# A change to a kernel

A Trainium2 kernel in raw Bass. Each change is traced through the code before it is run; then its result is given, and at the end why.

## The inputs

From the reference program:

~~~python
kernel_name = 'mk_perceiver_d1_seqx_r4_0cb857'
~~~

The reference program's inputs, by name, type and shape:

~~~text
x: float32 [128, 32, 256]
ctx_1024: float32 [128, 257, 256]
L0_xattn_Wq: float32 [256, 256]
L0_xattn_Wkv: float32 [256, 512]
L0_attn_Wq: float32 [256, 256]
L0_attn_Wk: float32 [256, 256]
L0_attn_Wv: float32 [256, 256]
L0_ffn_W1: float32 [256, 64]
L0_ffn_b1: float32 [64]
L0_ffn_W2: float32 [64, 8]
L0_ffn_b2: float32 [8]
L0_ffn_Wa: float32 [8, 256, 1024]
L0_ffn_Wb: float32 [8, 1024, 256]
~~~

## The kernel

This version passes the check below. Parts that the changes do not touch are left out, as marked.

~~~python
from contextlib import ExitStack
import concourse.bass as bass
from concourse import mybir
F32 = mybir.dt.float32
I32 = mybir.dt.int32
ALU = mybir.AluOpType
ACT = mybir.ActivationFunctionType
AX = mybir.AxisListType
ds = bass.ds
P = 128
B, T, D = 128, 32, 256
KEYS = 257
DC = D // P
GB = P // T
NG = B // GB
NR = 4
EPS = 1e-5
SCALE = 1.0 / 16.0
# ... lines 19 to 24 left out
PAD = SLOTS * T
def wait_for(eng, sem, count):
    if isinstance(count, int) and count <= 0:
        return
    eng.wait_ge(sem, count)
def wait_alone(eng, sem, count, seen):
    if isinstance(count, int) and count <= 0:
# ... lines 32 to 34 left out
def constants(nc, new, m):
    m.ident = new.sb("ident", [P, P])
    m.ones = new.sb("ones", [P, P])
    m.batch_mask = new.sb("batch_mask", [P, GB])
    m.time_mask = new.sb("time_mask", [P, T])
# ... lines 40 to 44 left out
    def build(pool):
        step = m.const_step
# ... lines 47 to 50 left out
        done(pool.memset(m.ident[:, :], 0.0))
        pool.affine_select(out=m.ident[:, :], in_=m.ident[:, :], compare_op=ALU.not_equal, fill=1.0,
# ... lines 53 to 55 left out
        done(pool.memset(m.batch_mask[:, :], 1.0))
        done(pool.affine_select(out=m.batch_mask[:, :], in_=m.batch_mask[:, :], compare_op=ALU.is_ge,
                                fill=0.0, base=0, pattern=[[-T, GB]], channel_multiplier=1))
        pool.affine_select(out=m.batch_mask[:, :], in_=m.batch_mask[:, :], compare_op=ALU.is_ge,
                           fill=0.0, base=T - 1, pattern=[[T, GB]], channel_multiplier=-1).then_inc(m.made, 1)
        done(pool.memset(m.time_mask[:, :], 0.0))
        for j in range(GB):
            last = pool.affine_select(out=m.time_mask[:, :], in_=m.time_mask[:, :], compare_op=ALU.not_equal,
                                      fill=1.0, base=-T * j, pattern=[[-1, T]], channel_multiplier=1)
            if j < GB - 1:
# ... lines 66 to 70 left out
def attention(nc, new, m, psum, x, context, w):
    sb, sem = new.sb, new.sem
    ring = lambda name, shape, n=2: [sb(f"{name}{i}", shape) for i in range(n)]
    ident, x_all, ret_q = m.ident, m.x_all, m.ret_q
    ctx_rows = ring("ctx_rows", [P, GB, 2, D], NR)
    ctx_last = ring("ctx_last", [GB, D], NR)
    ctxT = ring("ctxT", [P, GB, DC, KEYS])
    xn = ring("xn", [P, D])
    xnT = ring("xnT_a", [P, DC, P])
    qT = ring("qT", [P, DC, P])
    probs = ring("probs", [P, KEYS])
    last_p = ring("last_p", [P, GB])
    pT = ring("pT", [P, 2, P])
    last_pT = ring("last_pT", [GB, P])
    pv = ring("pv", [P, D])
    pvT = ring("pvT", [P, DC, P])
    xn2 = ring("xn2", [P, D])
    xn2T = ring("xn2T", [P, DC, P])
    ev = ring("ev", [P, T])
    vprod, var_eps = sb("vprod", [P, D]), sb("var_eps", [P, 1])
    bn6a, bn2a, rstd_a = ring("bn6a", [P, 6]), ring("bn2a", [P, 2]), ring("rstd_a", [P, 1])
    bn6b, bn2b, rstd_b = ring("bn6b", [P, 6]), ring("bn2b", [P, 2]), ring("rstd_b", [P, 1])
    mx, nmx, rowsum, rinv, vs = (ring(n, [P, 1]) for n in ("mx", "nmx", "rowsum", "rinv", "vs"))
    x_wq, x_wkv = sb("x_wq", [P, DC, D]), sb("x_wkv", [P, DC, 2 * D])
    a_wq, a_wv = sb("a_wq", [P, DC, D]), sb("a_wv", [P, DC, D])
    w_T = ring("w_T", [P, 2, D], 3)
    qk = sb("qk", [P, DC, D])
    wv_sum = sb("wv_sum", [P, D])
# ... lines 99 to 107 stand in the diff
    psU = psum[7][0:T, 0:D]
    w_in, x_first, x_rest = sem("w_in"), sem("x_first"), sem("x_rest")
    ctx_in = [sem(f"ctx_in{r}") for r in range(NR)]
    wT_done, wT_copied, w_product, w_product_copied = (
        sem(n) for n in ("wT_done", "wT_copied", "w_product", "w_product_copied"))
    seen, pool_seen = m.seen, m.pool_seen
    eps_a, eps_b = sem("eps_a"), sem("eps_b")
    st_a, ag_a, rs_a, st_b, ag_b, rs_b, mx_done, rinv_done, vs_done = (
        sem(n) for n in ("st_a", "ag_a", "rs_a", "st_b", "ag_b", "rs_b", "mx_done", "rinv_done", "vs_done"))
    xn_ready, xn_turned, xnT_ready, q_done, qT_ready = (
        sem(n) for n in ("xn_ready", "xn_turned", "xnT_ready", "q_done", "qT_ready"))
    ctx_turned = [sem(f"ctx_turned{j}") for j in range(GB)]
    ctxT_ready = [sem(f"ctxT_ready{j}") for j in range(GB)]
    last_turned, lastT_ready = sem("last_turned"), sem("lastT_ready")
    s_done, nmx_ready, p_ready, lp_ready, p_turned, pT_ready, lpT_ready = (
        sem(n) for n in ("s_done", "nmx_ready", "p_ready", "lp_ready", "p_turned", "pT_ready", "lpT_ready"))
    pv_done, pv_ready, pv_turned, pvT_ready, y_done, x2_ready = (
        sem(n) for n in ("pv_done", "pv_ready", "pv_turned", "pvT_ready", "y_done", "x2_ready"))
    xn2_ready, xn2_turned, xn2T_ready, r_done, r_copied, ev_ready, u_done = (
        sem(n) for n in ("xn2_ready", "xn2_turned", "xn2T_ready", "r_done", "r_copied", "ev_ready", "u_done"))
    m.psU = psU
    W_LOADS = 5
    X_CHUNKS = 8
    XC = NG // X_CHUNKS
    x_v = x.rearrange("(g p) d -> p g d", p=P)
    rows_v = context[:, 0:2 * P, :].rearrange("b (p c) d -> p b c d", c=2)
# ... lines 134 to 145 stand in the diff
            m.build_constants(pool)
            pool.memset(zero[:, :], 0.0).then_inc(m.made, 1)
            def rstd_of(g, ag, rs, eps_added, bn2, rstd, ready):
                wait_for(pool, ready, g - 1)
                wait_alone(pool, ag, g + 1, pool_seen)
# ... lines 151 to 157 stand in the diff
                    rstd_of(i - 2, ag_b, rs_b, eps_b, bn2b[r % 2], rstd_b[r % 2], xn2_ready)
            iterations(pool, step)
        @block.sync
        def _(sp):
            sp.dma_start(x_all[:, 0:XC * D].rearrange("p (g d) -> p g d", d=D), x_v[:, 0:XC, :]).then_inc(x_first, 16)
            for t, v in ((x_wq, w["x_wq"]), (x_wkv, w["x_wkv"]), (a_wv, w["a_wv"]), (a_wq, w["a_wq"]), (m.a_wk, w["a_wk"])):
                sp.dma_start(t[:, :, :], v.rearrange("(c p) n -> p c n", p=P)).then_inc(w_in, 16)
            def load(g, r):
                wait_for(sp, pv_done, g - (NR - 1))
                sp.dma_start(ctx_rows[r][:, :, :, :], rows_v[:, ds(g * GB, GB), :, :]).then_inc(ctx_in[r], 16)
                sp.dma_start(ctx_last[r][:, :], last_v[ds(g * GB, GB), :]).then_inc(ctx_in[r], 16)
            for g in range(NR):
                load(g, g)
            for j in range(1, X_CHUNKS):
                sp.dma_start(x_all[:, j * XC * D:(j + 1) * XC * D].rearrange("p (g d) -> p g d", d=D),
                             x_v[:, j * XC:(j + 1) * XC, :]).then_inc(x_rest, 16)
            with sp.Fori(1, NG // NR) as k:
                for r in range(NR):
                    load(k * NR + r, r)
        @block.tensor
        def _(pe):
            pe.wait_ge(m.made, m.all_made)
            pe.wait_ge(w_in, 16 * W_LOADS)
            for i, src in enumerate((x_wq, x_wkv, a_wv)):
                for kc in range(2):
                    for dc in range(DC):
                        o = kc * D + dc * P
                        last = pe.transpose(psum[i][:, o:o + P], src[:, dc, kc * P:kc * P + P], ident[:, :])
                last.then_inc(wT_done, 1)
            pe.wait_ge(wT_copied, 3)
            for dc in range(DC):
                for kc in range(2):
                    last = pe.matmul(psum[3][:, dc * D:(dc + 1) * D], w_T[0][:, kc, dc * P:(dc + 1) * P],
                                     w_T[1][:, kc, :], start=(kc == 0), stop=(kc == 1))
            last.then_inc(w_product, 1)
            for kc in range(2):
                last = pe.matmul(psum[4][:, 0:D], m.ones[:, :], w_T[2][:, kc, :], start=(kc == 0), stop=(kc == 1))
            last.then_inc(w_product, 1)
# ... lines 196 to 205 stand in the diff
                            o = dc * 2 * P + c * P
# ... lines 207 to 293 stand in the diff
            copy = lambda o, i: act.activation(o, i, ACT.Copy)
            for i in range(3):
                act.wait_ge(wT_done, i + 1)
                copy(w_T[i][:, :, :], psum[i][:, :].rearrange("p (c n) -> p c n", c=2)).then_inc(wT_copied, 1)
            act.wait_ge(w_product, 1)
            copy(qk[:, :, :], psum[3][:, :].rearrange("p (c n) -> p c n", c=DC)).then_inc(w_product_copied, 1)
            act.wait_ge(w_product, 2)
            copy(wv_sum[:, :], psum[4][:, 0:D]).then_inc(w_product_copied, 1)
            def context_copy(f, pf, j):
                wait_for(act, ctx_turned[j], f + 1)
# ... lines 304 to 350 stand in the diff
                dve.tensor_copy(ctxT[pf][:, j, :, 0:2 * P], psC[j % 2][:, :].rearrange("p (c n) -> p c n", c=DC)) \
                    .then_inc(ctxT_ready[j], 1)
            def moments(src, g, st, ag, rs, bn6, bn2):
                dve.bn_stats(bn6[:, :], src).then_inc(st, 1)
                wait_for(dve, rs, g - 1)
                wait_alone(dve, st, g + 1, seen)
                dve.bn_aggr(bn2[:, :], bn6[:, :]).then_inc(ag, 1)
            def normalise(src, g, ag, rs, bn2, rstd, dst, free, free_at, ready):
                wait_for(dve, rs, g + 1)
# ... lines 360 to 426 stand in the diff
    pairs = steps // 2
    with eng.Fori(2, pairs) as k:
        for r in range(2):
            step(k * 2 + r, r)
    for i in range(2 * pairs, steps + tail):
        step(i, i % 2)
def retention(nc, new, m, psum, kept):
    sb, sem = new.sb, new.sem
    C = 4
    NCH = NG // C
    W = C * D
    ident, x_all, ret_q, xnT = m.ident, m.x_all, m.ret_q, m.xnT
    u = sb("u", [T, D])
    uT = sb("uT", [P, DC, T])
    state = [sb(f"state{i}", [P, DC, T]) for i in range(2)]
    spread = sb("spread", [P, GB, GB, T])
    s_rows = sb("s_rows", [P, D])
    bn6 = [sb(f"bn6_{i}", [P, C, 6]) for i in range(2)]
    bn2 = [sb(f"bn2_{i}", [P, C, 2]) for i in range(2)]
    veps = sb("veps", [P, C])
# ... lines 447 to 453 left out
    psT = psum[0:2]
    psM, psRows, m.psMean = psum[2], psum[3], psum[7]
    m.psMean_v = psum[7][:, 0:DC * B].rearrange("p (c b) -> p c b", c=DC)
# ... lines 457 to 461 left out
    copied = [sem(f"r_copied{j}") for j in range(2)]
    kept_v = kept.rearrange("(g p) d -> p g d", p=P)
    with nc.Block() as block:
        @block.sync
        def _(sp):
            with sp.Fori(0, NCH) as i:
                sp.wait_ge(s["kept_ready"], i + 1)
                sp.dma_start(kept_v[:, ds(i * C, C), :],
                             x_all[:, ds(i * W, W)].rearrange("p (g d) -> p g d", d=D)).then_inc(s["stored"], 16)
            sp.wait_ge(s["stored"], 16 * NCH)
        @block.gpsimd
        def _(pool):
            for b in range(GB):
                last = pool.tensor_copy(spread[:, :, b, :], ident[:, :].rearrange("p (q i) -> p q i", q=GB))
            last.then_inc(s["consts_made"], 1)
            pool.memset(half4[:, :], -0.5).then_inc(s["consts_made"], 1)
            pool.memset(xnT[:, :, B * T:], 0.0).then_inc(s["pads"], 1)
            pool.wait_ge(s["consts_made"], 2)
            pool.wait_ge(s["rows_copied"], 1)
            def step(i, r):
                if is_in(i, 0, NCH - 1):
                    qs = ret_q[:, ds(i * W, W)].rearrange("p (g d) -> p g d", d=D)
                    pool.tensor_tensor(qs, qs, s_rows[:, :].unsqueeze(1).to_broadcast([P, C, D]), ALU.mult) \
                        .then_inc(s["q_scaled"], 1)
                if is_in(i, 1, NCH):
                    j, rj = i - 1, 1 - r
                    wait_for(pool, s["nmr_done"], i - 2)
                    wait_for(pool, s["xn_done"], i - 2)
                    wait_for(pool, s["rstd_done"], i - 1)
                    wait_alone(pool, s["ag_done"], i, m.pool_seen)
                    pool.tensor_scalar(veps[:, :], bn2[rj][:, :, 1], EPS, None, ALU.add).then_inc(s["veps_done"], 1)
                    wait_for(pool, s["veps_done"], i)
                    pool.tensor_tensor(rstd[rj][:, :], veps[:, :], half4[:, :], ALU.pow).then_inc(s["rstd_done"], 1)
                if is_in(i, 2, NCH + 1):
                    xs = x_all[:, ds((i - 2) * W, W)]
                    wait_for(pool, s["xn_done"], i - 1)
                    pool.tensor_tensor(xs, xs, xn3[r][:, :, :].rearrange("p g d -> p (g d)"), ALU.add).then_inc(s["kept_ready"], 1)
            two_deep(pool, NCH, 2, step)
        @block.vector
        def _(dve):
            dve.tensor_copy(u[:, :], m.psU).then_inc(s["u_copied"], 1)
            dve.wait_ge(s["m_done"], 1)
            mT = psM[:, 0:DC * T].rearrange("p (c t) -> p c t", c=DC)
            dve.tensor_copy(state[0][:, :, :], mT).then_inc(s["scan"], 1)
            for n, span in enumerate(SPANS):
# ... lines 507 to 509 left out
                dve.scalar_tensor_tensor(out=b[:, :, 1 + span:], in0=a[:, :, 1:T - span], scalar=GAMMA ** span,
                                         in1=a[:, :, 1 + span:], op0=ALU.mult, op1=ALU.add).then_inc(s["scan"], 1)
# ... lines 512 to 514 left out
            dve.tensor_copy(s_rows[:, :].rearrange("p (t c q) -> p q c t", c=DC, q=GB),
                            psRows[:, 0:D].rearrange("p (q c t) -> p q c t", q=GB, c=DC)).then_inc(s["rows_copied"], 1)
            def step(i, r):
                if is_in(i, 0, NCH - 1):
                    xs = x_all[:, ds(i * W, W)]
                    wait_for(dve, s["q_scaled"], i + 1)
                    dve.tensor_tensor(xs, xs, ret_q[:, ds(i * W, W)], ALU.add).then_inc(s["x3_done"], 1)
                    wait_for(dve, s["nmr_done"], i - 1)
                    wait_for(dve, s["rstd_done"], i - 1)
                    wait_alone(dve, s["x3_done"], i + 1, m.seen)
                    for g in range(C):
                        last = dve.bn_stats(bn6[r][:, g, :], x_all[:, ds(i * W + g * D, D)])
                    last.then_inc(s["st_done"], 1)
                    wait_alone(dve, s["st_done"], i + 1, m.seen)
                    for g in range(C):
                        last = dve.bn_aggr(bn2[r][:, g, :], bn6[r][:, g, :])
                    last.then_inc(s["ag_done"], 1)
                if is_in(i, 1, NCH):
                    rj = 1 - r
                    wait_for(dve, s["rstd_done"], i)
                    wait_for(dve, s["ag_done"], i)
                    wait_for(dve, s["xn_done"], i - 2)
                    dve.scalar_tensor_tensor(out=nmr[rj][:, :], in0=bn2[rj][:, :, 0], scalar=-1.0, in1=rstd[rj][:, :],
                                             op0=ALU.mult, op1=ALU.mult).then_inc(s["nmr_done"], 1)
            two_deep(dve, NCH, 1, step)
        @block.tensor
        def _(pe):
            pe.wait_ge(s["u_copied"], 1)
            for dc in range(DC):
                last = pe.transpose(psT[0][:, dc * T:(dc + 1) * T], u[:, dc * P:(dc + 1) * P], ident[0:T, 0:T])
            last.then_inc(s["u_turned"], 1)
            pe.wait_ge(s["uT_copied"], 1)
            for ec in range(DC):
                for dc in range(DC):
                    last = pe.matmul(psM[:, ec * T:(ec + 1) * T], m.a_wk[:, dc, ec * P:(ec + 1) * P], uT[:, dc, :],
# ... lines 550 to 553 left out
            for q in range(GB):
                last = pe.matmul(psRows[:, q * DC * T:(q + 1) * DC * T], spread[:, q, :, :].rearrange("p b i -> p (b i)"),
                                 final[:, :, :].rearrange("p c t -> p (c t)"), start=True, stop=True)
            last.then_inc(s["rows_done"], 1)
            def step(i, r):
                if is_in(i, 1, NCH):
                    j = 1 - r
                    for h in range(2):
                        wait_for(pe, copied[h], i - 1)
                        wait_for(pe, s["xn_done"], i)
                        for dc in range(DC):
                            for g in range(2):
                                o = (dc * 2 + g) * P
                                last = pe.transpose(psT[h][:, o:o + P], xn3[j][:, 2 * h + g, dc * P:(dc + 1) * P],
                                                    ident[:, :])
                        last.then_inc(turned[h], 1)
                    for dc in range(DC):
                        for g in range(C):
                            last = pe.matmul(m.psMean[:, ds((i - 1) * (C * GB) + dc * B + g * GB, GB)],
                                             xn3[j][:, g, dc * P:(dc + 1) * P], m.batch_mask[:, :],
                                             start=True, stop=True)
                    last.then_inc(s["mean_done"], 1)
            two_deep(pe, NCH, 1, step)
        @block.scalar
        def _(act):
            act.wait_ge(s["u_turned"], 1)
            act.activation(uT[:, :, :], psT[0][:, 0:DC * T].rearrange("p (c t) -> p c t", c=DC), ACT.Copy) \
                .then_inc(s["uT_copied"], 1)
            def step(i, r):
                if is_in(i, 1, NCH):
                    j = 1 - r
                    wait_for(act, s["nmr_done"], i)
                    wait_for(act, s["kept_ready"], i - 2)
                    wait_for(act, s["mean_done"], i - 2)
                    for g in range(C):
                        last = act.activation(xn3[j][:, g, :], x_all[:, ds((i - 1) * W + g * D, D)], ACT.Identity,
                                              bias=nmr[j][:, g:g + 1], scale=rstd[j][:, g:g + 1])
                    last.then_inc(s["xn_done"], 1)
                    for h in range(2):
                        wait_for(act, turned[h], i)
                        act.activation(xnT[:, :, ds((i - 1) * (C * P) + h * 2 * P, 2 * P)],
                                       psT[h][:, :].rearrange("p (c n) -> p c n", c=DC), ACT.Copy).then_inc(copied[h], 1)
            two_deep(act, NCH, 1, step)
def is_in(i, first, last):
    return not isinstance(i, int) or first <= i <= last
def router(nc, new, m, psum, w1, b1, w2, b2):
# ... lines 600 to 603 left out
    before = sb("before", [P, P])
# ... lines 605 to 611 left out
    mx, nmx, total, inv = (sb(n, [P, 1]) for n in ("r_mx", "r_nmx", "r_total", "r_inv"))
    ex, probs, rank, picked, share, weight = (small("r_" + n) for n in ("ex", "probs", "rank", "picked", "share", "weight"))
# ... lines 614 to 623 left out
    psH, psLg, psPos, psCnt, psW, psCol = psum[0][0:HID, 0:B], psum[1][:, 0:E], psum[2][:, 0:E], psum[3][:, 0:E], \
        psum[4][:, 0:NSLOT], psum[5][0:1, 0:NSLOT]
    loaded, made, mean_copied, h_done, hid_ready, lg_done, nmx_ready, ex_ready, picked_ready, pos_done, \
        hot_ready, wide_ready, w_done, col_done, w_copied, v = (
            sem("o_" + n) for n in ("loaded", "made", "mean_copied", "h_done", "hid_ready", "lg_done", "nmx_ready",
                                    "ex_ready", "picked_ready", "pos_done", "hot_ready", "wide_ready", "w_done",
                                    "col_done", "w_copied", "steps"))
    with nc.Block() as block:
# ... lines 632 to 638 left out
        def _(pool):
# ... lines 640 to 653 left out
            pool.iota(pad_col[:, :].rearrange("p (i s) -> p i s", s=SLOTS), pattern=[[0, TILES], [T, SLOTS]],
                      base=B * T + 1, channel_multiplier=0, **whole)
            pool.iota(batch_col[:, :], pattern=[[0, 1]], base=1, channel_multiplier=T, **whole)
# ... lines 657 to 680 left out
        def _(act):
            act.activation(mean[:, :, :], m.psMean_v, ACT.Copy, scale=1.0 / T).then_inc(mean_copied, 1)
            act.wait_ge(loaded, 64)
            act.wait_ge(h_done, 1)
            act.activation(hid[:, :], psH, ACT.Tanh, bias=b1_sb[:, :]).then_inc(hid_ready, 1)
            act.wait_ge(nmx_ready, 1)
            act.activation(ex[:, :], psLg, ACT.Exp, bias=nmx[:, :], accum_out=total[:, :]).then_inc(ex_ready, 1)
# ... lines 688 to 690 left out
        def _(dve):
# ... lines 692 to 699 left out
            done(dve.reduce_max(mx[:, :], psLg, AX.X))
            dve.tensor_scalar(nmx[:, :], mx[:, :], -1.0, None, ALU.mult).then_inc(nmx_ready, 1)
            dve.wait_ge(ex_ready, 1)
            dve.wait_ge(made, 1)
            done(dve.reciprocal(inv[:, :], total[:, :]))
            done(dve.tensor_scalar(probs[:, :], ex[:, :], inv[:, :], None, ALU.mult))
            dve.tensor_tensor(cmp[:, :, :], by_j(probs), by_e(probs), ALU.is_gt)
            done(dve.tensor_tensor(cmp2[:, :, :], by_j(probs), by_e(probs), ALU.is_equal))
            done(dve.tensor_tensor(cmp2[:, :, :], cmp2[:, :, :], lower[:, :, :], ALU.mult))
            done(dve.tensor_tensor(cmp[:, :, :], cmp[:, :, :], cmp2[:, :, :], ALU.add))
            done(dve.reduce_sum(rank[:, :], cmp[:, :, :], AX.X))
            dve.tensor_scalar(picked[:, :], rank[:, :], float(TOP), None, ALU.is_lt).then_inc(picked_ready, 1)
            dve.wait_ge(picked_ready, 1)
            done(dve.tensor_tensor(share[:, :], probs[:, :], picked[:, :], ALU.mult))
            done(dve.reduce_sum(total[:, :], share[:, :], AX.X))
            done(dve.reciprocal(inv[:, :], total[:, :]))
            done(dve.tensor_scalar(weight[:, :], share[:, :], inv[:, :], None, ALU.mult))
# ... lines 717 to 719 left out
            done(dve.reduce_sum(tiles[:, :], cmp[:, :, :], AX.X))
            done(dve.tensor_tensor(cmp[:, :, :], by_j(tiles), lower[:, :, :], ALU.mult))
# ... lines 722 to 795 left out
            def step(i, r):
                if is_in(i, -1, TILES - 2):
                    t, q = i + 1, 1 - r
                    v = registers(mybir.EngineType.Pool, t)
                    wait_for(pool, x_hi, t)
                    wait_for(pool, x_lo, t)
                    for j in range(SLOTS):
                        last = pool.tensor_copy(cols[:, :, j * T:(j + 1) * T], m.xnT[:, :, ds(v[j], T)])
                    last.then_inc(cols_ready, 1)
                    wait_for(pool, down_done[FC - 1], t - 1)
                    wait_for(pool, w_hi, 2 * t + 1)
                    pool.tensor_tensor(wa_s[q][1][:, :, :], raw_a[:, :, :], wa_s[q][0][:, :, :].bitcast(F32),
                                       ALU.subtract).then_inc(w_lo, 1)
                    wait_for(pool, w_hi, 2 * t + 2)
                    pool.tensor_tensor(wb_s[q][1][:, :, :], raw_b[:, :, :], wb_s[q][0][:, :, :].bitcast(F32),
                                       ALU.subtract).then_inc(w_lo, 1)
# ... lines 812 to 831 left out
            def step(i, r):
                for fc in range(FC):
                    if is_in(i, 0, TILES - 1):
                        wait_for(act, up_done[fc], i + 1)
                        wait_for(act, h_lo[(fc - 2) % FC], i + 1 if fc >= 2 else i)
                        act.activation(act_out[fc % 2][:, :], psH[fc % 4][:, :], ACT.Gelu_apprx_tanh) \
                            .then_inc(gelu_done[fc], 1)
                    if is_in(i, -1, TILES - 2) and 2 <= fc:
                        ready(i + 1, 1 - r, fc - 2)
# ... lines 841 to 904 left out
            def step(i, r):
                for fc in range(FC):
                    if is_in(i, 0, TILES - 1):
                        up(i, r, fc)
                        if fc >= 2:
                            down(i, r, fc - 2)
                    if is_in(i, 1, TILES) and fc < 2:
                        down(i - 1, 1 - r, FC - 2 + fc)
            run(pe, step)
def finish(nc, new, m, psum, kept, out):
# ... lines 915 to 931 left out
    with nc.Block() as block:
        @block.sync
        def _(sp):
            def step(i, r):
                wait_for(sp, added, i - (BUF - 1))
                sp.dma_start(split(base[r]), kept_v[:, ds(i * G, G), :]).then_inc(loaded[r], 16)
# ... lines 938 to 950 left out
        def _(dve):
            def step(i, r):
                wait_for(dve, loaded[r], (i - r) * (16 // BUF) + 16)
                wait_for(dve, stored[r], (i - r) * (16 // BUF))
                wait_for(dve, turned, i + 1)
                dve.tensor_tensor(res[r][:, :], psum[r][:, :], base[r][:, :], ALU.add).then_inc(added, 1)
            rounds(dve, step)
        @block.scalar
        def _(act):
            def step(i, r):
                wait_for(act, added, i + 1)
                act.dma_start(out_v[:, ds(i * G, G), :], split(res[r])).then_inc(stored[r], 16)
# ... lines 963 to 965 left out
class Room:
    def __init__(self, nc, stack, sems):
        self.nc, self.stack, self.sems = nc, stack, sems
    def sb(self, name, shape, dt=F32):
        return self.stack.enter_context(self.nc.sbuf_tensor(name, shape, dt))
    def sem(self, name):
        return self.sems.enter_context(self.nc.semaphore(name))
class Shared:
    pass
def program(nc, x, context, x_wq, x_wkv, a_wq, a_wk, a_wv, w1, b1, w2, b2, wa, wb, out):
    m = Shared()
    kept = nc.dram_tensor("kept", [B * T, D], F32, kind="Internal").ap()
    with ExitStack() as whole:
        new = Room(nc, whole, whole)
        psum = [whole.enter_context(nc.psum_tensor(f"bank{i}", [P, 512], F32)) for i in range(8)]
        constants(nc, new, m)
        m.xnT = new.sb("xnT", [P, DC, B * T + PAD])
        with ExitStack() as rows:
            held = Room(nc, rows, whole)
            m.x_all, m.ret_q = held.sb("x_all", [P, NG * D]), held.sb("ret_q", [P, NG * D])
# ... lines 986 to 1021 left out
~~~

## The check

Each version is built for the chip and then run in the instruction-level simulator with its race detector on. The run must end, and the outputs must be finite and agree with the reference within bounds. A version can fail by a data race, a semaphore race, a deadlock, NaN or inf, wrong values, a read of memory that it has not written, or a refusal by the build. The simulator fills memory that was never written with NaN and refuses most reads of bytes that still belong to an earlier tile.

## Change 1, to the kernel above

~~~diff
--- before.py
+++ after.py
@@ -99,9 +99,9 @@
     zero = sb("zero_a", [P, T])
     chunked = lambda bank, n: bank[:, 0:DC * n].rearrange("p (c n) -> p c n", c=DC)
     psC = psum[0:2]
-    psT = chunked(psum[2], P)
+    psT, psPV = chunked(psum[2], P), psum[2][:, 0:D]
     psX = chunked(psum[3], P)
-    psS, psPV = psum[4][:, 0:KEYS], psum[4][:, 0:D]
+    psS = psum[4][:, 0:KEYS]
     psP = psum[5]
     psL = psum[5][:, 3 * P:3 * P + DC * GB].rearrange("p (c b) -> p c b", c=DC)
     psY = psR = psum[6][:, 0:D]
@@ -134,12 +134,12 @@
     last_v = context[:, 2 * P, :]
     def iterations(eng, step):
         for i in range(NR):
-            step(i, i % NR, True, i >= 1, i >= 2)
+            step(i, i, True, i >= 1, i >= 2, i >= 3)
         with eng.Fori(1, NG // NR) as k:
             for r in range(NR):
-                step(k * NR + r, r, True, True, True)
-        step(NG, 0, False, True, True)
-        step(NG + 1, 1, False, False, True)
+                step(k * NR + r, r, True, True, True, True)
+        for i in range(NG, NG + 3):
+            step(i, i % NR, False, i < NG + 1, i < NG + 2, True)
     with nc.Block() as block:
         @block.gpsimd
         def _(pool):
@@ -151,7 +151,7 @@
                 pool.tensor_scalar(var_eps[:, :], bn2[:, 1:2], EPS, None, ALU.add).then_inc(eps_added, 1)
                 wait_for(pool, eps_added, g + 1)
                 pool.tensor_tensor(rstd[:, :], var_eps[:, :], m.minus_half[:, :], ALU.pow).then_inc(rs, 1)
-            def step(i, r, front, mid, back):
+            def step(i, r, front, mid, back, last_one):
                 if front:
                     rstd_of(i, ag_a, rs_a, eps_a, bn2a[r % 2], rstd_a[r % 2], xn_ready)
                 if back:
@@ -196,10 +196,8 @@
             pe.wait_ge(m.made, m.all_made + 1)
             pe.wait_ge(w_product_copied, 2)
             pe.matmul(psU, zero[:, :], wv_sum[:, :], start=True, stop=False, skip_group_check=True)
-            def turn_context(g, r, p, js):
+            def turn_context(g, r, js):
                 for j in js:
-                    if j == 0:
-                        wait_for(pe, ctx_in[r], (g - r) * (32 // NR) + 32)
                     wait_for(pe, ctxT_ready[(j + 2) % GB], g + 1 if j >= 2 else g)
                     for dc in range(DC):
                         for c in range(2):
@@ -207,87 +205,94 @@
                             last = pe.transpose(psC[j % 2][:, o:o + P], ctx_rows[r][:, j, c, dc * P:(dc + 1) * P],
                                                 ident[:, :])
                     last.then_inc(ctx_turned[j], 1)
-            def step(i, r, front, mid, back):
-                f, c, b = i, i - 1, i - 2
-                pf, pc, pb = r % 2, (r + 1) % 2, r % 2
+            def step(i, r, front, mid, back, last_one):
+                f, c, b, a = i, i - 1, i - 2, i - 3
+                even, odd = r % 2, (r + 1) % 2
                 rc = (r + NR - 1) % NR
-                if back:
-                    wait_for(pe, pv_ready, b + 1)
-                    wait_for(pe, xn2T_ready, b)
-                    for dc in range(DC):
-                        last = pe.transpose(psT[:, dc, :], pv[pb][:, dc * P:(dc + 1) * P], ident[:, :])
-                    last.then_inc(pv_turned, 1)
-                if front:
-                    turn_context(f, r, pf, (0, 1))
                 if mid:
                     for j in range(GB):
                         wait_for(pe, ctxT_ready[j], c + 1)
                     wait_for(pe, lastT_ready, c + 1)
                     wait_for(pe, qT_ready, c + 1)
-                    wait_for(pe, pv_ready, c)
+                    wait_for(pe, p_ready, c)
                     for dc in range(DC):
                         for j in range(GB):
-                            last = pe.matmul(psS[j * T:(j + 1) * T, :], qT[pc][:, dc, j * T:(j + 1) * T],
-                                             ctxT[pc][:, j, dc, :], start=(dc == 0), stop=(dc == DC - 1))
+                            last = pe.matmul(psS[j * T:(j + 1) * T, :], qT[odd][:, dc, j * T:(j + 1) * T],
+                                             ctxT[odd][:, j, dc, :], start=(dc == 0), stop=(dc == DC - 1))
                     last.then_inc(s_done, 1)
-                if back:
-                    wait_for(pe, pvT_ready, b + 1)
-                    wait_for(pe, r_copied, b)
-                    for dc in range(DC):
-                        last = pe.matmul(psY, pvT[pb][:, dc, :], x_wkv[:, dc, D:2 * D], start=(dc == 0),
-                                         stop=(dc == DC - 1))
-                    last.then_inc(y_done, 1)
                 if front:
-                    wait_for(pe, pT_ready, f - 1)
-                    wait_for(pe, lpT_ready, f - 1)
-                    turn_context(f, r, pf, (2, 3))
+                    wait_for(pe, pT_ready, c)
+                    wait_for(pe, lpT_ready, c)
+                    wait_for(pe, ctx_in[r], (f - r) * (32 // NR) + 32)
+                    wait_for(pe, ctxT_ready[2], f)
                     for dc in range(DC):
                         last = pe.transpose(psL[:, dc, :], ctx_last[r][:, dc * P:(dc + 1) * P], ident[0:GB, 0:GB])
                     last.then_inc(last_turned, 1)
-                    wait_for(pe, xn_ready, f + 1)
-                    wait_for(pe, qT_ready, f)
-                    for dc in range(DC):
-                        last = pe.transpose(psX[:, dc, :], xn[pf][:, dc * P:(dc + 1) * P], ident[:, :])
-                    last.then_inc(xn_turned, 1)
+                if last_one:
+                    wait_for(pe, xn2_ready, a + 1)
+                    wait_for(pe, pv_ready, b)
+                    for dc in range(DC):
+                        last = pe.transpose(psT[:, dc, :], xn2[odd][:, dc * P:(dc + 1) * P], ident[:, :])
+                    last.then_inc(xn2_turned, 1)
+                if front:
+                    turn_context(f, r, (0, 1))
+                if last_one:
+                    wait_for(pe, xn2T_ready, a + 1)
+                    wait_for(pe, x2_ready, b)
+                    for dc in range(DC):
+                        last = pe.matmul(psR, xn2T[odd][:, dc, :], a_wq[:, dc, :], start=(dc == 0), stop=(dc == DC - 1))
+                    last.then_inc(r_done, 1)
+                if back:
+                    wait_for(pe, pv_ready, b + 1)
+                    wait_for(pe, xn2T_ready, a + 1)
+                    for dc in range(DC):
+                        last = pe.transpose(psT[:, dc, :], pv[even][:, dc * P:(dc + 1) * P], ident[:, :])
+                    last.then_inc(pv_turned, 1)
                 if mid:
                     wait_for(pe, p_ready, c + 1)
                     wait_for(pe, lp_ready, c + 1)
                     if front:
                         wait_for(pe, lastT_ready, f + 1)
                     for h in range(2):
-                        pe.transpose(psP[:, h * P:(h + 1) * P], probs[pc][:, h * P:(h + 1) * P], ident[:, :])
-                    pe.transpose(psP[0:GB, 2 * P:3 * P], last_p[pc][:, :], ident[:, :]).then_inc(p_turned, 1)
+                        pe.transpose(psP[:, h * P:(h + 1) * P], probs[odd][:, h * P:(h + 1) * P], ident[:, :])
+                    pe.transpose(psP[0:GB, 2 * P:3 * P], last_p[odd][:, :], ident[:, :]).then_inc(p_turned, 1)
+                if front:
+                    wait_for(pe, xn_ready, f + 1)
+                    wait_for(pe, qT_ready, f)
+                    for dc in range(DC):
+                        last = pe.transpose(psX[:, dc, :], xn[even][:, dc * P:(dc + 1) * P], ident[:, :])
+                    last.then_inc(xn_turned, 1)
                 if back:
-                    wait_for(pe, xn2_ready, b + 1)
-                    for dc in range(DC):
-                        last = pe.transpose(psT[:, dc, :], xn2[pb][:, dc * P:(dc + 1) * P], ident[:, :])
-                    last.then_inc(xn2_turned, 1)
+                    wait_for(pe, pvT_ready, b + 1)
+                    wait_for(pe, r_copied, a + 1)
+                    for dc in range(DC):
+                        last = pe.matmul(psY, pvT[even][:, dc, :], x_wkv[:, dc, D:2 * D], start=(dc == 0),
+                                         stop=(dc == DC - 1))
+                    last.then_inc(y_done, 1)
+                if last_one:
+                    wait_for(pe, ev_ready, a + 1)
+                    pe.matmul(psU, ev[odd][:, :], xn2[odd][:, :], start=False, stop=(isinstance(i, int) and i == NG + 2),
+                              skip_group_check=True).then_inc(u_done, 1)
                 if front:
+                    turn_context(f, r, (2, 3))
                     wait_for(pe, xnT_ready, f + 1)
                     for ec in range(DC):
                         for dc in range(DC):
-                            last = pe.matmul(psX[:, ec, :], qk[:, dc, ec * P:(ec + 1) * P], xnT[pf][:, dc, :],
+                            last = pe.matmul(psX[:, ec, :], qk[:, dc, ec * P:(ec + 1) * P], xnT[even][:, dc, :],
                                              start=(dc == 0), stop=(dc == DC - 1))
                     last.then_inc(q_done, 1)
                 if mid:
                     wait_for(pe, pT_ready, c + 1)
                     wait_for(pe, lpT_ready, c + 1)
-                    pe.matmul(psPV, last_pT[pc][:, :], ctx_last[rc][:, :], start=True, stop=False,
+                    wait_for(pe, pvT_ready, b + 1)
+                    pe.matmul(psPV, last_pT[odd][:, :], ctx_last[rc][:, :], start=True, stop=False,
                               skip_group_check=True)
                     for h in range(2):
                         for j in range(GB):
-                            last = pe.matmul(psPV[j * T:(j + 1) * T, :], pT[pc][:, h, j * T:(j + 1) * T],
+                            last = pe.matmul(psPV[j * T:(j + 1) * T, :], pT[odd][:, h, j * T:(j + 1) * T],
                                              ctx_rows[rc][:, j, h, :], start=False, stop=(h == 1),
                                              skip_group_check=True)
                     last.then_inc(pv_done, 1)
-                if back:
-                    wait_for(pe, xn2T_ready, b + 1)
-                    for dc in range(DC):
-                        last = pe.matmul(psR, xn2T[pb][:, dc, :], a_wq[:, dc, :], start=(dc == 0), stop=(dc == DC - 1))
-                    last.then_inc(r_done, 1)
-                    wait_for(pe, ev_ready, b + 1)
-                    pe.matmul(psU, ev[pb][:, :], xn2[pb][:, :], start=False, stop=(isinstance(i, int) and i == NG + 1),
-                              skip_group_check=True).then_inc(u_done, 1)
             iterations(pe, step)
         @block.scalar
         def _(act):
@@ -304,47 +309,45 @@
                 wait_for(act, s_done, f - 1)
                 copy(ctxT[pf][:, j, :, 0:2 * P], psC[j % 2][:, :].rearrange("p (c n) -> p c n", c=DC)) \
                     .then_inc(ctxT_ready[j], 1)
-            def step(i, r, front, mid, back):
-                f, c, b = i, i - 1, i - 2
-                pf, pc, pb = r % 2, (r + 1) % 2, r % 2
-                if back:
-                    wait_for(act, pv_turned, b + 1)
-                    wait_for(act, y_done, b - 1)
-                    copy(pvT[pb][:, :, :], psT).then_inc(pvT_ready, 1)
-                if front:
-                    context_copy(f, pf, 1)
+            def step(i, r, front, mid, back, last_one):
+                f, c, b, a = i, i - 1, i - 2, i - 3
+                even, odd = r % 2, (r + 1) % 2
+                if last_one:
+                    wait_for(act, xn2_turned, a + 1)
+                    wait_for(act, r_done, a)
+                    copy(xn2T[odd][:, :, :], psT).then_inc(xn2T_ready, 1)
                 if mid:
                     wait_for(act, nmx_ready, c + 1)
                     wait_for(act, p_turned, c - 1)
                     wait_for(act, lp_ready, c - 1)
-                    act.activation(probs[pc][:, :], psS, ACT.Exp, bias=nmx[pc][:, :], scale=SCALE,
-                                   accum_out=rowsum[pc][:, :]).then_inc(p_ready, 1)
+                    act.activation(probs[odd][:, :], psS, ACT.Exp, bias=nmx[odd][:, :], scale=SCALE,
+                                   accum_out=rowsum[odd][:, :]).then_inc(p_ready, 1)
                 if front:
-                    context_copy(f, pf, 3)
+                    context_copy(f, even, 1)
+                if last_one:
+                    wait_for(act, r_done, a + 1)
+                    copy(ret_q[:, ds(a * D, D)], psR).then_inc(r_copied, 1)
+                if back:
+                    wait_for(act, pv_turned, b + 1)
+                    wait_for(act, y_done, b - 1)
+                    copy(pvT[even][:, :, :], psT).then_inc(pvT_ready, 1)
+                if front:
                     wait_for(act, xn_turned, f + 1)
                     wait_for(act, q_done, f - 1)
-                    copy(xnT[pf][:, :, :], psX).then_inc(xnT_ready, 1)
-                if back:
-                    wait_for(act, xn2_turned, b + 1)
-                    wait_for(act, r_done, b - 1)
-                    copy(xn2T[pb][:, :, :], psT).then_inc(xn2T_ready, 1)
-                if front:
+                    copy(xnT[even][:, :, :], psX).then_inc(xnT_ready, 1)
+                    context_copy(f, even, 3)
                     wait_for(act, q_done, f + 1)
                     wait_for(act, s_done, f - 1)
-                    copy(qT[pf][:, :, :], psX).then_inc(qT_ready, 1)
+                    copy(qT[even][:, :, :], psX).then_inc(qT_ready, 1)
                 if mid:
                     wait_for(act, pv_done, c + 1)
                     wait_for(act, pv_turned, c - 1)
-                    copy(pv[pc][:, :], psPV).then_inc(pv_ready, 1)
-                if back:
-                    wait_for(act, r_done, b + 1)
-                    copy(ret_q[:, ds(b * D, D)], psR).then_inc(r_copied, 1)
+                    copy(pv[odd][:, :], psPV).then_inc(pv_ready, 1)
             iterations(act, step)
         @block.vector
         def _(dve):
             dve.wait_ge(m.made, m.all_made)
             dve.wait_ge(w_product_copied, 2)
-            dve.wait_ge(x_first, 16)
             def context_copy(f, pf, j):
                 wait_for(dve, ctx_turned[j], f + 1)
                 wait_for(dve, s_done, f - 1)
@@ -360,67 +363,66 @@
                 wait_for(dve, ag, g + 1)
                 wait_for(dve, free, free_at)
                 dve.tensor_scalar(dst, src, bn2[:, 0:1], rstd[:, :], ALU.subtract, ALU.mult).then_inc(ready, 1)
-            def step(i, r, front, mid, back):
-                f, c, b = i, i - 1, i - 2
-                pf, pc, pb = r % 2, (r + 1) % 2, r % 2
+            def step(i, r, front, mid, back, last_one):
+                f, c, b, a = i, i - 1, i - 2, i - 3
+                even, odd = r % 2, (r + 1) % 2
+                if isinstance(i, int) and i == 0:
+                    dve.wait_ge(x_first, 16)
+                if isinstance(i, int) and i == NR - 1:
+                    dve.wait_ge(x_rest, 16 * (X_CHUNKS - 1))
                 if front:
-                    context_copy(f, pf, 0)
-                    moments(x_all[:, ds(f * D, D)], f, st_a, ag_a, rs_a, bn6a[pf], bn2a[pf])
+                    moments(x_all[:, ds(f * D, D)], f, st_a, ag_a, rs_a, bn6a[even], bn2a[even])
                 if mid:
                     wait_for(dve, s_done, c + 1)
-                    dve.reduce_max(mx[pc][:, :], psS, AX.X).then_inc(mx_done, 1)
+                    dve.reduce_max(mx[odd][:, :], psS, AX.X).then_inc(mx_done, 1)
                     wait_for(dve, mx_done, c + 1)
                     wait_for(dve, p_ready, c - 1)
-                    dve.tensor_scalar(nmx[pc][:, :], mx[pc][:, :], -SCALE, None, ALU.mult).then_inc(nmx_ready, 1)
+                    dve.tensor_scalar(nmx[odd][:, :], mx[odd][:, :], -SCALE, None, ALU.mult).then_inc(nmx_ready, 1)
                 if front:
-                    normalise(x_all[:, ds(f * D, D)], f, ag_a, rs_a, bn2a[pf], rstd_a[pf],
-                              xn[pf][:, :], xn_turned, f - 1, xn_ready)
+                    wait_for(dve, last_turned, f + 1)
+                    wait_for(dve, s_done, f - 1)
+                    dve.tensor_copy(ctxT[even][:, :, :, 2 * P:KEYS].rearrange("p b c o -> p c (b o)"), psL) \
+                        .then_inc(lastT_ready, 1)
+                    context_copy(f, even, 0)
+                if last_one:
+                    wait_for(dve, xn2_ready, a + 1)
+                    dve.tensor_tensor_reduce(out=vprod[:, :], in0=xn2[odd][:, :], in1=wv_sum[:, :], scale=1.0,
+                                             scalar=0.0, op0=ALU.mult, op1=ALU.add,
+                                             accum_out=vs[odd][:, :]).then_inc(vs_done, 1)
+                if mid:
+                    wait_for(dve, p_ready, c + 1)
+                    wait_for(dve, p_turned, c - 1)
+                    dve.tensor_scalar(last_p[odd][:, :], m.batch_mask[:, :], probs[odd][:, 2 * P:KEYS], None,
+                                      ALU.mult).then_inc(lp_ready, 1)
+                    dve.reciprocal(rinv[odd][:, :], rowsum[odd][:, :]).then_inc(rinv_done, 1)
+                if front:
+                    normalise(x_all[:, ds(f * D, D)], f, ag_a, rs_a, bn2a[even], rstd_a[even],
+                              xn[even][:, :], xn_turned, f - 1, xn_ready)
+                if mid:
+                    wait_for(dve, p_turned, c + 1)
+                    wait_for(dve, pv_done, c - 1)
+                    dve.tensor_copy(pT[odd][:, :, :], psP[:, 0:2 * P].rearrange("p (c n) -> p c n", c=2)) \
+                        .then_inc(pT_ready, 1)
+                    dve.tensor_copy(last_pT[odd][:, :], psP[0:GB, 2 * P:3 * P]).then_inc(lpT_ready, 1)
+                if last_one:
+                    wait_for(dve, vs_done, a + 1)
+                    wait_for(dve, u_done, a)
+                    dve.tensor_scalar(ev[odd][:, :], m.time_mask[:, :], vs[odd][:, :], None, ALU.mult) \
+                        .then_inc(ev_ready, 1)
                 if back:
                     wait_for(dve, y_done, b + 1)
                     wait_for(dve, rinv_done, b + 1)
                     xs = x_all[:, ds(b * D, D)]
-                    dve.scalar_tensor_tensor(out=xs, in0=psY, scalar=rinv[pb][:, :], in1=xs, op0=ALU.mult,
+                    dve.scalar_tensor_tensor(out=xs, in0=psY, scalar=rinv[even][:, :], in1=xs, op0=ALU.mult,
                                              op1=ALU.add).then_inc(x2_ready, 1)
                     wait_alone(dve, x2_ready, b + 1, seen)
-                    moments(x_all[:, ds(b * D, D)], b, st_b, ag_b, rs_b, bn6b[pb], bn2b[pb])
+                    moments(x_all[:, ds(b * D, D)], b, st_b, ag_b, rs_b, bn6b[even], bn2b[even])
                 if front:
-                    context_copy(f, pf, 2)
-                    wait_for(dve, last_turned, f + 1)
-                    dve.tensor_copy(ctxT[pf][:, :, :, 2 * P:KEYS].rearrange("p b c o -> p c (b o)"), psL) \
-                        .then_inc(lastT_ready, 1)
+                    context_copy(f, even, 2)
                 if back:
-                    normalise(x_all[:, ds(b * D, D)], b, ag_b, rs_b, bn2b[pb], rstd_b[pb],
-                              xn2[pb][:, :], u_done, b - 1, xn2_ready)
-                if mid:
-                    wait_for(dve, p_ready, c + 1)
-                    wait_for(dve, p_turned, c - 1)
-                    dve.tensor_scalar(last_p[pc][:, :], m.batch_mask[:, :], probs[pc][:, 2 * P:KEYS], None,
-                                      ALU.mult).then_inc(lp_ready, 1)
-                    dve.reciprocal(rinv[pc][:, :], rowsum[pc][:, :]).then_inc(rinv_done, 1)
-                if back:
-                    wait_for(dve, xn2_ready, b + 1)
-                    dve.tensor_tensor_reduce(out=vprod[:, :], in0=xn2[pb][:, :], in1=wv_sum[:, :], scale=1.0,
-                                             scalar=0.0, op0=ALU.mult, op1=ALU.add,
-                                             accum_out=vs[pb][:, :]).then_inc(vs_done, 1)
-                if mid:
-                    wait_for(dve, p_turned, c + 1)
-                    wait_for(dve, pv_done, c - 1)
-                    dve.tensor_copy(pT[pc][:, :, :], psP[:, 0:2 * P].rearrange("p (c n) -> p c n", c=2)) \
-                        .then_inc(pT_ready, 1)
-                    dve.tensor_copy(last_pT[pc][:, :], psP[0:GB, 2 * P:3 * P]).then_inc(lpT_ready, 1)
-                if back:
-                    wait_for(dve, vs_done, b + 1)
-                    wait_for(dve, u_done, b - 1)
-                    dve.tensor_scalar(ev[pb][:, :], m.time_mask[:, :], vs[pb][:, :], None, ALU.mult) \
-                        .then_inc(ev_ready, 1)
-            for i in range(NR):
-                step(i, i % NR, True, i >= 1, i >= 2)
-            dve.wait_ge(x_rest, 16 * (X_CHUNKS - 1))
-            with dve.Fori(1, NG // NR) as k:
-                for r in range(NR):
-                    step(k * NR + r, r, True, True, True)
-            step(NG, 0, False, True, True)
-            step(NG + 1, 1, False, False, True)
+                    normalise(x_all[:, ds(b * D, D)], b, ag_b, rs_b, bn2b[even], rstd_b[even],
+                              xn2[even][:, :], u_done, b - 1, xn2_ready)
+            iterations(dve, step)
 def two_deep(eng, steps, tail, step):
     for i in range(4):
         step(i, i % 2)
~~~

### Trace

1. Hunks, in order.
 - Bank table: `psPV` moves from bank 4 to `psum[2][:, 0:D]`, the same 1 KiB as `psT`. `psS` keeps bank 4.
 - `iterations`: a fourth stage `last_one` with a = i - 3. NG = 128 / 4 = 32, so steps run 0..34.
 - Pool `step`: one more argument only.
 - `turn_context`: loses the `ctx_in` wait and the parameter `p`.
 - PE step: xn2 transpose, psR and psU move to stage a. The order and waits change, including `pv_ready`, `p_ready`, `r_copied` and `x2_ready`.
 - ACT step: xn2T and ret_q copies move to stage a, and the pv copy becomes last.
 - DVE step: vprod and ev move to stage a. lastT comes earlier and the x waits move inside the step.

2. Trip structure. The prologue calls i = 0..3 with `i >= 1, i >= 2, i >= 3`. Fori(1, 8) with four bodies covers i = 4..31. The tail is 32 (mid, back, last), 33 (back, last), 34 (last). Stage a covers 0..31 over i = 3..34, and stage b covers 0..31 over i = 2..33. Since NR = 4, r % 2 equals i % 2; a = i - 3 has parity `odd`, b has `even`, c has `odd`. Slots agree. The psU stop is at i = NG + 2 = 34, the last trip.

3. Context input. PE now has `wait_for(pe, ctx_in[r], (f - r) * (32 // NR) + 32)` before the `ctx_last` transpose. At f = 5, r = 1 this is 64, two loads of 32 each. `turn_context(f, r, (0, 1))` comes later on PE, so both reads are covered. Reload g waits `pv_done` >= g - 3, which is pv(g - 4), the last reader of that slot.

4. Bank 5: could psL(f) meet reads of psP? PE waits `pT_ready` and `lpT_ready` at c, so the copies for i - 2 are finished. The old psL was read under `lastT_ready` c + 1 in the mid block. Before the probs transposes PE waits `lastT_ready` f + 1, so DVE has left the bank. Closed.

5. Bank 4: psS(c) waits `p_ready` c, the Exp of c - 1. That Exp waited `nmx_ready`, which follows `reduce_max`. With psPV gone from this bank both readers are covered.

6. Bank 6: psR(a) waits `x2_ready` b, so psY(b - 1), produced in step i - 1, has been read. psY(b) waits `r_copied` a + 1, so ret_q(a) has been copied. Alternation closes.

7. Bank 2 has three writers in one step: xn2 transpose (a), pv transpose (b), psPV (c). Check the two later handovers first. The pv transpose waits `xn2T_ready` a + 1, the read of the xn2 transpose. psPV waits `pvT_ready` b + 1, the read of the pv transpose. Both counts match.

8. The remaining handover is psPV of step i - 1 to the xn2 transpose of step i. The first such trip is i = 3: a = 0, b = 1, c = 2. Step 2 on PE ended with `pe.matmul(psPV, ...)` for c = 1, giving `pv_done` 2. ACT reads it by `copy(pv[odd][:, :], psPV).then_inc(pv_ready, 1)`, which takes `pv_ready` from 1 to 2. Step 3 on PE has:
 `wait_for(pe, xn2_ready, a + 1)` = 1
 `wait_for(pe, pv_ready, b)` = 1
 and then transposes into `psT[:, dc, :]`. The value 1 is reached by the copy of pv(0). Nothing in this pair waits for the copy of pv(1).

9. Does another wait order it? PE step 3 first waits `ctxT_ready[j]` 3, `lastT_ready` 3, `qT_ready` 3 and `p_ready` 2. On ACT, `qT_ready` 3 is the increment just before `wait_for(act, pv_done, c + 1)` and the pv copy; it does not cover that later copy. `ctxT_ready[1]`, `ctxT_ready[3]` and `p_ready` are earlier on ACT still. PE part two waits `pT_ready` 2, `lpT_ready` 2, `ctx_in[3]` and `ctxT_ready[2]` 3. The DVE ones belong to DVE step 2, before or at `context_copy(f, even, 2)`.

10. Could `xn2_ready` 1 imply it indirectly? It comes from DVE step 2 for b = 0: it needs `y_done` 1, `st_b`, `ag_b`, the pool's `rs_b`, and the preceding `context_copy` on `ctx_turned[2]` 3. PE issues those turns before the q matmuls and psPV(1). No DVE or pool wait names `pv_ready`. The chain therefore stops short of ACT's pv(1) copy.

11. The accesses conflict. ACT reads columns 0..255 of bank 2 on all 128 partitions. PE's two transposes write `psT`, columns 0..255 of the same partitions. The Trainium skill's PSUM page says TensorE and ScalarE on one bank and quadrant at once is a collision, with no arbitration. If the transposes land first, pv(1) takes xn2 data. At i = 10 the pattern is the same: `pv_ready` 8 is waited, while pv(8) makes it 9. At i = 33, `pv_ready` 31 is waited and pv(31) makes 32; PE then has no mid or front block in between.

12. Is there a cycle that would stop the run sooner? In a full step PE does psS, psL, the xn2 turn, ctx 0 and 1, psR, then the pv turn. ACT does xn2T, Exp, ctx 1, ret_q, pvT. Exp needs nmx, which DVE gives after moments and `s_done`. Probs turn needs lp, after `lastT_ready` and ctx 0, both already produced by PE. The xn turn needs normalise, placed after lp. psU needs ev, which DVE gives after `p_turned`. ctx 2 and 3 need ctxT 0 and 1, then xnT, q, and psPV on `pT_ready`. Every wait points back. The first steps have no nonexistent producer, since `wait_for` skips counts <= 0 for ints.

13. Rings with the longer xn2 life: normalise(b) writes `xn2[even]` after `u_done` b - 1, so psU(b - 2) is done, and the transpose of b - 2 precedes it on PE. The vprod(b - 2) read has `vs_done` awaited by ev in an earlier step. `ev` has `u_done` a before the ev write. `xn2T(a)` waits `r_done` a, stricter than the ring needs. `x_rest` is waited at i = 3, before f = 4 reads chunk 1 (XC = 4).

14. Ranking: every other handover closes. The one fault is the off-by-one count on bank 2, met at step 3: no semaphore edge joins ACT's pv(1) read and PE's xn2(0) write. It is unordered on every schedule, whether or not timing makes the values wrong, so the race detector should report it before any comparison of values.

Verdict before the run: it fails with a data race (chance of passing: 4 in 100).

### Result

The version failed with a data race.

~~~text
PsumBankConflict: PSUM bank conflict (core 0): Activation READ(bank2) and the earlier PE WRITE(bank2) both use PSUM bank 2, partitions 0-31, and nothing orders them: the earlier instruction is PE instruction #147 and engine Activation is only synchronized with PE instructions through #135.
Prior Instruction I-511 :  PE Matmult out=[dt.float32@bank2_set+128:[[512, 128], [1, 128]]] in=[dt.float32@ident_set:[[128, 128], [1, 128]], dt.float32@xn20_set+128:[[256, 128], [1, 128]]] start_tensor_calc=True stop_tensor_calc=True is_transpose=True tile_size=(128, 128) tile_position=(0, 0)  update:S[xn2_turned]++1
Current Instruction I-1069 : ACT Activation wait:S[pv_done]>=2 out=[dt.float32@pv1_set:[[256, 128], [1, 256]]] in=[dt.float32@bank2_set:[[512, 128], [1, 256]], 0, 1, 0] func=ActivationFunctionType.Copy  update:S[pv_ready]++1
~~~

## Trying a fix

Steps 8 to 11 found this. PE #147 is the second `xn20` transpose at i = 3; ACT reads bank 2 behind `pv_done` >= 2, but PE waited `pv_ready` 1. It needs b + 1, guarded by `back`: step 34 would otherwise ask for 33 of 32.

~~~diff
--- before.py
+++ after.py
@@ -231,5 +231,6 @@
                 if last_one:
                     wait_for(pe, xn2_ready, a + 1)
-                    wait_for(pe, pv_ready, b)
+                    if back:
+                        wait_for(pe, pv_ready, b + 1)
                     for dc in range(DC):
                         last = pe.transpose(psT[:, dc, :], xn2[odd][:, dc * P:(dc + 1) * P], ident[:, :])
~~~

psPV of step i - 1 holds chunk b, so `pv_ready` b + 1 orders its copy before the xn2 transpose. ACT makes that copy at the end of step i - 1, from products PE has already issued, so no cycle arises. Step 33 asks for 32, the last count; step 34 skips the wait, and step 33's `pvT_ready` 32 covers bank 2. The other handovers recount closed; a second fault hidden by this one is the remaining risk. Chance of passing: 90 in 100.

The patched version passed the check.

The run confirms that the patched wait orders pv(b)'s copy before the xn2 transpose, with no deadlock in the tail; the patched version was not run on a chip. It cures the fault. It gives up the overlap of that copy with the transpose, which one shared bank forbids, and keeps the fourth stage and the bank move. The same guarded wait could stand ahead of the `if mid:` block of the `psS` matmuls, outside it so that step 33 keeps it; that would order more, and was not run.

## Why change 1 failed

Conflicting accesses of two engines to one PSUM bank in the same quadrant must be ordered by semaphores, directly or through other waits; the rule comes from the check's message and the Trainium skill's PSUM page. Before the change `psPV` shared bank 4 with `psS`, and `wait_for(pe, pv_ready, c)` stood before the scores, so each pv copy was awaited before its bank was written again.

A chip is exposed too: simultaneous access to a bank and quadrant is not arbitrated and corrupts reads, and an early transpose would overwrite pv(1). Whether the timing is met was not run.

The trace in hindsight. The forecast was right. Step 8 decided it, and steps 9 and 10 rightly ruled out an indirect edge. Recounting i = 10 (waits 8, needs 9) and i = 33 (waits 31, needs 32) agrees with step 11. The failing run stopped at the race and so left steps 3 to 6, 12 and 13 open. The patched version keeps those other handovers, and its pass supports them in the simulator only.

To carry over. When a PSUM view moves into a bank that other stages already use, list the bank's writers in PE order across the step boundary and check that each is ordered, by its own wait or through another, after the last reader of the previous contents. If stages are skewed, turn b or c into an item number before comparing counts.
